# A change to a kernel

A Trainium2 kernel in raw Bass. Each change is traced through the code before it is run; then its result is given, and at the end why.

## The inputs

From the reference program:

~~~python
kernel_name = 'mk_xattn_seq_d1_seqx_r2_03d48e'
~~~

The reference program's inputs, by name, type and shape:

~~~text
x: float32 [4, 1024, 1024]
ctx_2048: float32 [4, 1601, 1024]
mask_Bx1xSxS2_ff0: float32 [4, 1, 1024, 1601]
L0_xattn_Wq: float32 [1024, 1024]
L0_xattn_bq: float32 [1024]
L0_xattn_Wk: float32 [1024, 256]
L0_xattn_bk: float32 [256]
L0_xattn_Wv: float32 [1024, 256]
L0_xattn_bv: float32 [256]
L0_xattn_Wo: float32 [1024, 1024]
L0_xattn_bo: float32 [1024]
L0_xattn_gamma: float32 [1024]
L0_xattn_beta: float32 [1024]
~~~

## The kernel

This version passes the check below. Parts that the changes do not touch are left out, as marked.

~~~python
from contextlib import ExitStack
import numpy as np
import concourse.bass as bass
from concourse import mybir
F32 = mybir.dt.float32
F32R = mybir.dt.float32r
ALU = mybir.AluOpType
ACT = mybir.ActivationFunctionType
P = 128
B, L, H = 4, 1024, 1024
S = 1601
NH, KVH, HD = 32, 8, 32
G = NH // KVH
KV = KVH * HD
KT = H // P
SCALE = float(HD) ** -0.5
EPS = 1e-6
XC = 512
NXC = B * L // XC
CC = 402
CSTART = (0, 400, 800, S - CC)
NCC = len(CSTART)
VSUB = (0, 128, 256, CC - P)
LQ = 512
NLQ = B * L // LQ
NSTEP = NLQ * KVH
ST = -(-S // P)
SLAST = S - (ST - 1) * P
STACK = 3 * HD
SHIFT = STACK + 3
OQ = 256
MT = B * L // P
FMAX = 3.0e38
FAR = 1.0e37
SPAD = 1604
HALVES = ((0, 400, 400), (800, 1202, 402))
def xattn_program(nc, x, ctx_kv, mask, wq, bq, wk, bk, wv, bv, wo, bo, gamma, beta, out):
    x_flat = x.rearrange("b l h -> (b l) h")
    ctx_flat = ctx_kv.rearrange("b s h -> (b s) h")
    mask_flat = mask.rearrange("b o l s -> (b o l) s")
    out_flat = out.rearrange("b l h -> (b l) h")
    q_dram = nc.dram_tensor("q_parts", [NLQ, KVH, 2, P, LQ], F32, kind="Internal").ap()
    k_dram = nc.dram_tensor("k_parts", [B, 2, KV, S], F32, kind="Internal").ap()
    v_dram = nc.dram_tensor("v_rows", [B * S, KV], F32, kind="Internal").ap()
    a_dram = nc.dram_tensor("attended", [NSTEP, P, LQ], F32, kind="Internal").ap()
    with ExitStack() as whole:
        ident = whole.enter_context(nc.sbuf_tensor("ident", [P, P], F32))
        mask_sum = whole.enter_context(nc.sbuf_tensor("mask_sum", [P, MT], F32))
        project(nc, x_flat, ctx_flat, mask_flat, wq, bq, wk, bk, wv, bv, q_dram, k_dram, v_dram, ident, mask_sum)
        attend(nc, mask_flat, q_dram, k_dram, v_dram, a_dram, ident, mask_sum)
        output(nc, x_flat, wo, bo, gamma, beta, a_dram, out_flat)
def project(nc, x_flat, ctx_flat, mask_flat, wq, bq, wk, bk, wv, bv, q_dram, k_dram, v_dram, ident, mask_sum):
    with ExitStack() as held:
        def sb(name, shape, dt=F32):
            return held.enter_context(nc.sbuf_tensor(name, shape, dt))
        def sem(name):
            return held.enter_context(nc.semaphore(name))
# ... lines 58 to 63 left out
        with ExitStack() as staging:
            w_raw = staging.enter_context(nc.sbuf_tensor("w_raw", [P, KT, H], F32))
            kv_raw = staging.enter_context(nc.sbuf_tensor("kv_raw", [P, 2, KT, KV], F32))
            wq_in, wk_in, wv_in, bias_in = (staging.enter_context(nc.semaphore(n)) for n in ("wq_in", "wk_in", "wv_in", "bias_in"))
            w_hi_done, w_lo_done = (staging.enter_context(nc.semaphore(n)) for n in ("w_hi_done", "w_lo_done"))
            ident_zero, ident_done = (staging.enter_context(nc.semaphore(n)) for n in ("ident_zero", "ident_done"))
# ... lines 70 to 76 left out
            def _(sp):
                sp.dma_start(w_raw[:], wq.rearrange("(t p) n -> p t n", p=P)).then_inc(wq_in, 16)
                sp.dma_start(kv_raw[:, 0], wk.rearrange("(t p) n -> p t n", p=P)).then_inc(wk_in, 16)
                sp.dma_start(kv_raw[:, 1], wv.rearrange("(t p) n -> p t n", p=P)).then_inc(wv_in, 16)
                with nc.allow_non_contiguous_dma(reason="biases by column"):
                    sp.dma_start(bq_col[:], bq.rearrange("(c p) -> p c", p=P)).then_inc(bias_in, 16)
                    sp.dma_start(bk_col[:], bk.rearrange("(c p) -> p c", p=P)).then_inc(bias_in, 16)
                sp.dma_start(bv_row[:], bv.partition_broadcast(P)).then_inc(bias_in, 16)
            @block.scalar
            def _(act):
                for raw_in, raw, hi, _ in parts:
                    act.wait_ge(raw_in, 16)
                    for t in range(KT):
                        nc.scalar.copy(hi[:, t, :], raw[:, t, :]).then_inc(w_hi_done, 1)
            @block.vector
            def _(dve):
                n = 0
                for _, raw, hi, lo in parts:
                    for t in range(KT):
                        n += 1
                        dve.wait_ge(w_hi_done, n)
                        nc.vector.tensor_tensor(lo[:, t, :], raw[:, t, :], hi[:, t, :].bitcast(F32), ALU.subtract).then_inc(w_lo_done, 1)
                dve.wait_ge(bias_in, 48)
                nc.vector.tensor_scalar(bq_scaled[:], bq_col[:], SCALE, None, ALU.mult).then_inc(w_lo_done, 1)
                dve.wait_ge(w_lo_done, 3 * KT + 1)
            @block.gpsimd
            def _(pool):
                nc.gpsimd.memset(ident[:], 0.0).then_inc(ident_zero, 1)
                pool.wait_ge(ident_zero, 1)
                nc.gpsimd.affine_select(out=ident[:], in_=ident[:], compare_op=ALU.not_equal, fill=1.0, base=0,
                                        pattern=[[-1, P]], channel_multiplier=1).then_inc(ident_done, 1)
                pool.wait_ge(ident_done, 1)
        MPC = MT // (B * NCC)
# ... lines 110 to 117 left out
        turned = [held.enter_context(nc.psum_tensor(f"turned{i}", [P, XC], F32)) for i in range(2)]
        summed = [held.enter_context(nc.psum_tensor(f"summed{i}", [P, XC], F32)) for i in range(4)]
# ... lines 120 to 134 left out
        XG, CG = KT, KV // P + len(VSUB)
        NX_SLICE, NX_SUM, NX_PART = NXC * KT, NXC * XG, NXC * XG // 2
        def slices(kind, c):
            return c * KT if kind == "x" else c * KT + NX_SLICE
        def sums(kind, c):
            return c * XG if kind == "x" else c * CG + NX_SUM
# ... lines 141 to 146 left out
        def _(sp):
            def load_x(c):
                sp.dma_start(rows[:], x_flat[bass.ds(c * XC, XC), :].rearrange("(t p) h -> p t h", p=P)).then_inc(rows_in, 16)
            load_x(0)
            with sp.Fori(1, NXC) as c:
                sp.wait_ge(turn_done, c * KT)
                load_x(c)
            with sp.Fori(0, B) as b:
                for n, start in enumerate(CSTART):
                    sp.wait_ge(turn_done, b * (NCC * KT) + (NX_SLICE + n * KT))
                    sp.dma_start(rows[:, 0:3, :], ctx_flat[bass.ds(b * S + start, 3 * P), :].rearrange("(t p) h -> p t h", p=P)).then_inc(rows_in, 16)
                    sp.dma_start(rows[0:CC - 3 * P, 3, :], ctx_flat[bass.ds(b * S + (start + 3 * P), CC - 3 * P), :]).then_inc(rows_in, 16)
# ... lines 159 to 258 left out
            def split_lo(kind, c, par):
                n0 = slices(kind, c)
                for t in range(KT):
                    dve.wait_ge(hi_done, n0 + (t + 1))
                    w = width(kind)
                    nc.vector.tensor_tensor(t_lo[par][:, t, 0:w], turned[t % 2][:, 0:w], t_hi[par][:, t, 0:w].bitcast(F32), ALU.subtract).then_inc(lo_done, 1)
# ... lines 265 to 307 left out
        def _(pool):
            for i in range(2):
                pool.sem_inc(part_free[i], 1)
                pool.sem_inc(v_free[i], 1)
            with pool.Fori(0, NXC) as c:
                for g in range(KT):
                    pool.wait_ge(part_lo, c * XG + (g + 1))
                    for n, part in enumerate((o_hi, o_lo)):
                        dst = q_dram[bass.ds(c, 1), g, n].rearrange("a p l -> (a p) l")
                        pool.dma_start(dst, part[g % 2][:].bitcast(F32)).then_inc(part_stored, 16)
                    pool.wait_ge(part_stored, c * (32 * XG) + 32 * (g + 1))
                    pool.sem_inc(part_free[g % 2], 1)
            with pool.Fori(0, B) as b:
                for n, start in enumerate(CSTART):
                    for g in range(KV // P):
                        seq = NXC * XG + n * (KV // P) + g + 1
                        pool.wait_ge(part_lo, b * (NCC * KV // P) + seq)
                        for m, part in enumerate((o_hi, o_lo)):
                            dst = k_dram[bass.ds(b, 1), m, g * P:(g + 1) * P, start:start + CC].rearrange("b p s -> (b p) s")
                            pool.dma_start(dst, part[g % 2][:, 0:CC].bitcast(F32)).then_inc(part_stored, 16)
                        pool.wait_ge(part_stored, b * (32 * NCC * KV // P) + 32 * seq)
                        pool.sem_inc(part_free[g % 2], 1)
                    for j, v0 in enumerate(VSUB):
                        pool.wait_ge(sum_read, b * (NCC * CG) + (NX_SUM + n * CG + KV // P + j + 1 + 4))
                        pool.dma_start(v_dram[bass.ds(b * S + (start + v0), P), :], v_out[j % 2][:]).then_inc(v_stored, 16)
                        pool.wait_ge(v_stored, b * (16 * NCC * len(VSUB)) + 16 * (n * len(VSUB) + j + 1))
                        pool.sem_inc(v_free[j % 2], 1)
def attend(nc, mask_flat, q_dram, k_dram, v_dram, a_dram, ident, mask_sum):
    QUAD = 4
    NQUAD = NSTEP // QUAD
    NROW = G * LQ // P
    LEAD = 5
    PACE = [n * 2 * NROW // (ST * G) for n in range(ST * G + 1)]
    LAG = 2
    POOL = (0, 1, 2, 5, 6, 7, 9, 10)
    DVE = (3, 4, 8)
    RECIP_AT, NORM_AT = 8, 12
    ADD_AT = (13, 23)
    SUMS_AT = 2
    TURN_AT = 10
    NPOOL, NDVE = len(POOL) - 1, len(DVE) - 1
    RING = 4
    QB = 4
    NLT = LQ // P
    def adds(tiles, st):
        return max(tiles.index(st), 1)
    with ExitStack() as held:
        def sb(name, shape, dt=F32):
            return held.enter_context(nc.sbuf_tensor(name, shape, dt))
        def sem(name):
            return held.enter_context(nc.semaphore(name))
        q_sb = [sb(f"q_sb{i}", [SHIFT, G, LQ], F32R) for i in range(QB)]
        k_sb = [sb(f"k_sb{i}", [SHIFT, SPAD], F32R) for i in range(QB)]
        v_sb = [sb(f"v_sb{i}", [P, ST, HD]) for i in range(QB)]
# ... lines 362 to 369 left out
        weights = [sb(f"weights{i}", [P, G, LQ]) for i in range(RING)]
        sum_pool = [sb(f"sum_pool{i}", [P, G, LQ]) for i in range(2)]
        sum_dve = [sb(f"sum_dve{i}", [P, G, LQ]) for i in range(2)]
        ones = sb("ones", [P, HD])
        mixed_sb = sb("mixed_sb", [P, LQ])
        recip = sb("recip", [P, LQ])
        attended = [sb(f"attended{i}", [P, LQ]) for i in range(2)]
        count = sb("count", [P, 1])
        flag = sb("flag", [1, 1], mybir.dt.int32)
        score = [held.enter_context(nc.psum_tensor(f"score{i}", [P, 2, 512], F32)) for i in range(2)]
        logit = [held.enter_context(nc.psum_tensor(f"logit{i}", [P, LQ], F32)) for i in range(2)]
        mixed = held.enter_context(nc.psum_tensor("mixed", [P, LQ], F32))
        denom = held.enter_context(nc.psum_tensor("denom", [P, LQ], F32))
        const_done = sem("const_done")
        count_done = sem("count_done")
        total_done = sem("count_total")
# ... lines 386 to 392 left out
        v_in = [sem(f"v_in{i}") for i in range(QB)]
# ... lines 394 to 402 left out
        exp_done = sem("exp_done")
        pool_added = sem("pool_added")
        dve_added = sem("dve_added")
        mix_done = sem("mix_done")
        mixed_copied = sem("mixed_copied")
        denom_done = sem("denom_done")
        recip_done = sem("recip_done")
        norm_done = sem("norm_done")
        stored = [sem(f"stored{i}") for i in range(2)]
        LOGITS0, MIX0, MAX0 = QB * ST * G, QB * ST, 2 * NROW
        block = held.enter_context(nc.Block())
        @block.sync
# ... lines 415 to 479 left out
        def _(pe):
# ... lines 481 to 486 left out
            def scores(quad, m, j):
                buf, k = m // NROW % QB, m % NROW
                lt, h = k // G, k % G
                if k == 0 and j == 0:
                    pe.wait_ge(qk_in[buf], quad * 96 + 96 * (m // (NROW * QUAD) + 1))
                if not (isinstance(quad, int) and quad * QUAD * NROW + m == 0):
                    pe.wait_ge(max_done, quad * (2 * QUAD * NROW) + (2 * m + j - 1 + MAX0))
                s0, s1, w = HALVES[j]
                for c, start in enumerate((s0, s1)):
                    last = nc.tensor.matmul(score[j][:, c, 0:w], q_sb[buf][0:STACK, h, lt * P:(lt + 1) * P], k_sb[buf][0:STACK, start:start + w], start=True, stop=True)
                last.then_inc(score_done, 1)
            def turn(step):
                pe.wait_ge(rest_done, step * 4 + 4)
                if not (isinstance(step, int) and step < 2):
                    pe.wait_ge(recip_done, step * NLT - NLT)
                pe.sem_inc(parts_seen, 1)
                nc.tensor.transpose(denom[0:3 * NROW, 0:P], parts[:].bitcast(F32).rearrange("p a r -> p (a r)"), ident[:]).then_inc(turn_done, 1)
            def logits(quad, s, st, h, masked):
                n = (s * ST + st) * G + h
                if st == 0 and h == 0:
                    pe.wait_ge(shift_in[s], quad * 48 + 48)
                    if masked:
                        pe.wait_ge(mask_exp_ready, quad + 1)
                if not (isinstance(quad, int) and quad == 0 and n < 2):
                    pe.wait_ge(exp_done, quad * (QUAD * ST * G) + (n - 1))
                w = min(P, S - st * P)
                keys = slice(st * P, st * P + w)
                bank = logit[h % 2]
                if masked:
                    for lt in range(NLT):
                        nc.tensor.matmul(bank[0:w, lt * P:(lt + 1) * P], mask_exp[:, lt, keys], ident[:], start=(lt == 0), stop=False, skip_group_check=True)
                nc.tensor.matmul(bank[0:w, :], k_sb[s][:, keys], q_sb[s][:, h, :], start=not masked, stop=True, skip_group_check=masked).then_inc(logit_done, 1)
            def sum_heads(out, lhs, rhs, w, start, stop):
                for h in range(G):
                    last = nc.tensor.matmul(out[h * HD:(h + 1) * HD, :], lhs, rhs[0:w, h, :], start=start, stop=stop)
                return last
            def mix(quad, tile):
                s, st = tile // ST % QUAD, tile % ST
                if st == 0:
                    pe.wait_ge(v_in[s], quad * 32 + 32)
                    if not (isinstance(quad, int) and quad * QUAD + s == 0):
                        pe.wait_ge(mixed_copied, quad * QUAD + s)
                pe.wait_ge(exp_done, quad * (QUAD * ST * G) + (tile + 1) * G)
                w = min(P, S - st * P)
                last = sum_heads(mixed, v_sb[s][0:w, st, :], weights[tile % RING], w, st == 0, st == ST - 1)
                if st >= ST - 2:
                    if st == ST - 2:
                        pe.wait_ge(turn_copied, NSTEP if isinstance(quad, int) and quad * QUAD + tile // ST == NSTEP - 1 else quad * QUAD + (tile // ST + 2))
                    last = sum_heads(denom, ones[0:w, :], weights[tile % RING], w, st == ST - 2, False)
                last.then_inc(mix_done, 1)
            def denominators(step, par):
                pe.wait_ge(dve_added, step * (NDVE * G) + NDVE * G)
                sum_heads(denom, ones[:], sum_dve[par], P, False, False)
                pe.wait_ge(pool_added, step * NPOOL + NPOOL)
                sum_heads(denom, ones[:], sum_pool[par], P, False, True).then_inc(denom_done, 1)
            def quad_steps(quad, masked, first=False, last=False):
                for s in range(QUAD):
                    for st in range(ST):
                        tile = s * ST + st
                        for h in range(G):
                            logits(quad, s, st, h, masked)
                            for k in range(PACE[st * G + h], PACE[st * G + h + 1]):
                                m = NROW * (s + 1) + LEAD + k // 2
                                if not (last and m >= QUAD * NROW):
                                    scores(quad, m, k % 2)
                            if h == 1 and not (first and tile < LAG):
                                mix(quad, tile - LAG)
                        if st == SUMS_AT and not (first and s == 0):
                            denominators(quad * QUAD + (s - 1), (s - 1) % 2)
                        if st == TURN_AT and not (last and s == QUAD - 1):
                            turn(quad * QUAD + (s + 1))
            def steps(masked):
# ... lines 559 to 565 left out
                    quad_steps(quad, masked)
                quad_steps(NQUAD - 1, masked, last=True)
                for tile in range(QUAD * ST - LAG, QUAD * ST):
                    mix(NQUAD - 1, tile)
                denominators(NSTEP - 1, 1)
            pe.wait_ge(flag_done, 1)
            any_mask = pe.value_load(flag[0:1, 0:1], min_val=0, max_val=1)
# ... lines 573 to 577 left out
        def _(dve):
            dve.sem_inc(max_done, MAX0)
            nc.vector.tensor_reduce(count[:], mask_sum[:], mybir.AxisListType.X, ALU.add).then_inc(count_done, 1)
            dve.wait_ge(total_done, 1)
            nc.vector.tensor_scalar(flag[:], denom[0:1, 0:1], 0.0, None, ALU.not_equal).then_inc(flag_done, 1)
# ... lines 583 to 599 left out
            def split(step, par):
# ... lines 601 to 609 left out
                dve.wait_ge(rest_done, step * 4 + 3)
                nc.vector.tensor_tensor(parts[:, 2, :], rest[:], parts[:, 1, :].bitcast(F32), ALU.subtract).then_inc(rest_done, 1)
            def add(quad, s, n, h):
                step, tile = quad * QUAD + s, s * ST + DVE[n + 1]
                if n == 0:
                    dve.wait_ge(denom_done, step + 1)
                    first = weights[(s * ST + DVE[0]) % RING]
                else:
                    dve.wait_ge(dve_added, step * (NDVE * G) + ((n - 1) * G + h + 1))
                    first = sum_dve[s % 2]
                dve.wait_ge(exp_done, quad * (QUAD * ST * G) + (tile * G + h + 1))
                nc.vector.tensor_tensor(sum_dve[s % 2][:, h, :], first[:, h, :], weights[tile % RING][:, h, :], ALU.add).then_inc(dve_added, 1)
            def reciprocals(step, lt):
                cols = slice(lt * P, (lt + 1) * P)
                dve.wait_ge(denom_done, step + 3)
                if not (isinstance(step, int) and step == 0):
                    dve.wait_ge(norm_done, step)
                nc.vector.reciprocal(recip[:, cols], denom[:, cols]).then_inc(recip_done, 1)
            def normalise(step, par, uses):
                dve.wait_ge(recip_done, step * NLT + NLT)
                dve.wait_ge(mixed_copied, step + 1)
                dve.wait_ge(stored[par], uses)
                nc.vector.tensor_tensor(attended[par][:], mixed_sb[:], recip[:], ALU.mult).then_inc(norm_done, 1)
            def quad_steps(quad, first=False, last=False):
                for s in range(QUAD):
                    for k in range(2 * NROW):
                        m = NROW * (s + 1) + LEAD + k // 2
                        if not (last and m >= QUAD * NROW):
                            maxima(quad, m, k % 2)
                        if k == 2 * (NROW - LEAD) - 1 and not (last and s == QUAD - 1):
                            split(quad * QUAD + (s + 1), (s + 1) % 2)
                        if not (first and s == 0):
                            if k in range(RECIP_AT, RECIP_AT + NLT):
                                reciprocals(quad * QUAD + (s - 1), k - RECIP_AT)
                            if k == NORM_AT:
                                normalise(quad * QUAD + (s - 1), (s - 1) % 2, quad * 32 + (16 * ((s - 1) // 2) + 32))
                        for n, at in enumerate(ADD_AT):
                            if k in range(at, at + G):
                                add(quad, s, n, k - at)
# ... lines 649 to 654 left out
            with dve.Fori(1, NQUAD - 1) as quad:
                quad_steps(quad)
            quad_steps(NQUAD - 1, last=True)
            for lt in range(NLT):
                reciprocals(NSTEP - 1, lt)
            normalise(NSTEP - 1, 1, 16 * (NSTEP // 2 - 1) + 32)
        @block.scalar
        def _(act):
            for i in range(2):
                act.sem_inc(stored[i], 32)
            def exponents(quad, s, st, h):
                tile = s * ST + st
                if h == 0 and not (isinstance(quad, int) and quad == 0 and tile < RING):
                    act.wait_ge(mix_done, quad * (QUAD * ST) + (tile - RING + 1 + MIX0))
                    before, old = (tile - RING) // ST, (tile - RING) % ST
                    if old in POOL:
                        act.wait_ge(pool_added, quad * (QUAD * NPOOL) + (before * NPOOL + adds(POOL, old)))
                    if old in DVE:
                        act.wait_ge(dve_added, quad * (QUAD * NDVE * G) + (before * NDVE + adds(DVE, old)) * G)
                act.wait_ge(logit_done, quad * (QUAD * ST * G) + (tile * G + h + 1 + LOGITS0))
                w = min(P, S - st * P)
                nc.scalar.activation(weights[tile % RING][0:w, h, :], logit[h % 2][0:w, :], ACT.Exp).then_inc(exp_done, 1)
            def shift(step, j, before, uses):
                act.wait_ge(turn_done, step + 1)
                if before is not None:
                    act.wait_ge(shift_in[before], uses)
                nc.scalar.copy(parts_t[:], denom[0:3 * NROW, 0:P]).then_inc(turn_copied, 1)
                act.wait_ge(turn_copied, step + 1)
                for a in range(3):
                    act.dma_start(q_sb[j][STACK + a:STACK + a + 1].bitcast(F32).rearrange("a h (t l) -> a (h t) l", l=P),
                                  parts_t[a * NROW:(a + 1) * NROW, :].bitcast(F32)).then_inc(shift_in[j], 16)
            def copy_mixed(step, tiles):
                act.wait_ge(mix_done, tiles)
                if not (isinstance(step, int) and step == 0):
                    act.wait_ge(norm_done, step)
                nc.scalar.copy(mixed_sb[:], mixed[:]).then_inc(mixed_copied, 1)
            def store(step, par):
                act.wait_ge(norm_done, step + 1)
                act.dma_start(a_dram[bass.ds(step, 1)].rearrange("a p l -> (a p) l"), attended[par][:]).then_inc(stored[par], 16)
            def quad_steps(quad, first=False, last=False):
                for s in range(QUAD):
                    for st in range(ST):
                        for h in range(G):
                            exponents(quad, s, st, h)
                        if not (first and s == 0):
                            if st == 1:
                                copy_mixed(quad * QUAD + (s - 1), quad * (QUAD * ST) + (s * ST + MIX0))
                            if st == ST - 3:
                                store(quad * QUAD + (s - 1), (s - 1) % 2)
                        if st == TURN_AT and not (last and s == QUAD - 1):
                            shift(quad * QUAD + (s + 1), (s + 1) % QB, s, quad * 48 + 48)
            shift(0, 0, None, 0)
            quad_steps(0, first=True)
            with act.Fori(1, NQUAD - 1) as quad:
                quad_steps(quad)
            quad_steps(NQUAD - 1, last=True)
            copy_mixed(NSTEP - 1, NSTEP * ST + MIX0)
            store(NSTEP - 1, 1)
            for i in range(2):
                act.wait_ge(stored[i], 32 + 16 * (NSTEP // 2))
def output(nc, x_flat, wo, bo, gamma, beta, a_dram, out_flat):
    NT = OQ // P
    NOB = B * L // OQ
    with ExitStack() as held:
        def sb(name, shape, dt=F32):
            return held.enter_context(nc.sbuf_tensor(name, shape, dt))
        def sem(name):
            return held.enter_context(nc.semaphore(name))
        wo_raw = sb("wo_raw", [P, KVH, H])
        wo_hi, wo_lo = sb("wo_hi", [P, KVH, H], F32R), sb("wo_lo", [P, KVH, H], F32R)
        bo_row, gamma_row, beta_row = sb("bo_row", [P, H]), sb("gamma_row", [P, H]), sb("beta_row", [P, H])
        a_in = [sb(f"a_in{i}", [P, KVH, OQ]) for i in range(2)]
        a_hi = [sb(f"a_hi{i}", [P, KVH, OQ], F32R) for i in range(2)]
        a_lo = [sb(f"a_lo{i}", [P, KVH, OQ], F32R) for i in range(2)]
        resid = [sb(f"resid{i}", [P, H]) for i in range(NT)]
        total = [sb(f"total{i}", [P, H]) for i in range(NT)]
# ... lines 731 to 734 left out
        acc = [held.enter_context(nc.psum_tensor(f"acc{i}", [P, 2, 512], F32)) for i in range(NT)]
        w_in, rows_in = sem("wo_in"), sem("rows_const_in")
        w_hi_done, w_lo_done = sem("wo_hi_done"), sem("wo_lo_done")
        eps_done = sem("eps_done")
        a_landed = [sem(f"a_landed{i}") for i in range(2)]
        a_hi_done, a_lo_done = sem("a_hi_done"), sem("a_lo_done")
        x_landed = [sem(f"x_landed{i}") for i in range(NT)]
        resid_done = sem("resid_done")
        proj_done = sem("proj_done")
        total_done = sem("total_done")
# ... lines 745 to 747 left out
        recip_done = sem("std_recip_done")
        scaled = sem("scaled")
        final = sem("final")
        stored = sem("out_stored")
        free = [sem(f"total_free{i}") for i in range(NT)]
        block = held.enter_context(nc.Block())
        @block.sync
        def _(sp):
            sp.dma_start(wo_raw[:], wo.rearrange("(t p) n -> p t n", p=P)).then_inc(w_in, 16)
            for row, src in ((bo_row, bo), (gamma_row, gamma), (beta_row, beta)):
                sp.dma_start(row[:], src.partition_broadcast(P)).then_inc(rows_in, 16)
            with sp.Fori(0, NOB // 2) as i:
                for j in range(2):
                    sp.wait_ge(a_lo_done, i * 2 + (j + 1))
                    sp.dma_start(a_in[j][:], a_dram[bass.ds(i * KVH, KVH), :, j * OQ:(j + 1) * OQ].rearrange("k p l -> p k l")).then_inc(a_landed[j], 16)
                    for t in range(NT):
                        sp.wait_ge(total_done, i * (2 * NT) + (j * NT + t + 1))
                        sp.dma_start(resid[t][:], x_flat[bass.ds(i * (2 * OQ) + (j * OQ + t * P), P), :]).then_inc(x_landed[t], 16)
        @block.tensor
        def _(pe):
            pe.sem_inc(proj_done, 2 * NT)
            pe.wait_ge(w_lo_done, KVH)
            with pe.Fori(0, NOB // 2) as i:
                for j in range(2):
                    pe.wait_ge(a_lo_done, i * 2 + (j + 3))
                    for t in range(NT):
                        pe.wait_ge(total_done, i * (2 * NT) + (j * NT + t + 1))
                        cols = slice(t * P, (t + 1) * P)
                        for n in range(2):
                            out_cols = slice(n * 512, (n + 1) * 512)
                            terms = [(a, w, k) for a, w in ((a_hi[j], wo_hi), (a_lo[j], wo_hi), (a_hi[j], wo_lo)) for k in range(KVH)]
                            for m, (a, w, k) in enumerate(terms):
                                last = nc.tensor.matmul(acc[t][:, n, :], a[:, k, cols], w[:, k, out_cols], start=(m == 0), stop=(m == len(terms) - 1))
                        last.then_inc(proj_done, 1)
        @block.scalar
        def _(act):
            act.wait_ge(w_in, 16)
            for k in range(KVH):
                nc.scalar.copy(wo_hi[:, k, :], wo_raw[:, k, :]).then_inc(w_hi_done, 1)
            act.wait_ge(eps_done, 1)
            def split_hi(pair, j):
                act.wait_ge(a_landed[j], pair * 16 + 16)
                act.wait_ge(proj_done, (pair * 2 + j) * NT + NT)
                nc.scalar.copy(a_hi[j][:], a_in[j][:]).then_inc(a_hi_done, 1)
            def deviations(pair, j):
                for t in range(NT):
                    act.wait_ge(chain, ((pair * 2 + j) * NT + (t + 1)) * 3)
                    nc.scalar.activation(spread[t][:, 0:1], moments[t][:, 1:2], ACT.Sqrt, bias=eps[:]).then_inc(std_done, 1)
            split_hi(0, 0)
            with act.Fori(0, NOB // 2 - 1) as i:
                split_hi(i, 1)
                deviations(i, 0)
                split_hi(i + 1, 0)
                deviations(i, 1)
            split_hi(NOB // 2 - 1, 1)
            deviations(NOB // 2 - 1, 0)
            deviations(NOB // 2 - 1, 1)
        @block.vector
        def _(dve):
            dve.sem_inc(a_lo_done, 2)
            dve.sem_inc(total_done, NT)
            for k in range(KVH):
                dve.wait_ge(w_hi_done, k + 1)
                nc.vector.tensor_tensor(wo_lo[:, k, :], wo_raw[:, k, :], wo_hi[:, k, :].bitcast(F32), ALU.subtract).then_inc(w_lo_done, 1)
            def split_lo(i, j):
                dve.wait_ge(a_hi_done, i * 2 + (j + 1))
                nc.vector.tensor_tensor(a_lo[j][:], a_in[j][:], a_hi[j][:].bitcast(F32), ALU.subtract).then_inc(a_lo_done, 1)
            def norm(i, j):
                for t in range(NT):
                    n = i * (2 * NT) + (j * NT + t)
                    dve.wait_ge(proj_done, n + (2 * NT + 1))
                    dve.wait_ge(resid_done, n + 1)
                    dve.wait_ge(free[t], i * 2 + (j + 1))
                    nc.vector.tensor_tensor(total[t][:].rearrange("p (c n) -> p c n", c=2), acc[t][:], resid[t][:].rearrange("p (c n) -> p c n", c=2), ALU.add).then_inc(total_done, 1)
                    dve.wait_ge(total_done, n + (NT + 1))
                    for c in range(2):
                        nc.vector.bn_stats(stats[t][:, c, :], total[t][:, c * 512:(c + 1) * 512]).then_inc(chain, 1)
                    dve.wait_ge(chain, n * 3 + 2)
                    dve.sem_inc(stats_seen, 1)
                    nc.vector.bn_aggr(moments[t][:], stats[t][:].rearrange("p c s -> p (c s)")).then_inc(chain, 1)
                    dve.wait_ge(std_done, n + 1)
                    nc.vector.reciprocal(spread[t][:, 1:2], spread[t][:, 0:1]).then_inc(recip_done, 1)
                    dve.wait_ge(recip_done, n + 1)
                    nc.vector.tensor_scalar(total[t][:], total[t][:], moments[t][:, 0:1], spread[t][:, 1:2], ALU.subtract, ALU.mult).then_inc(scaled, 1)
                    dve.wait_ge(scaled, n * 2 + 1)
                    nc.vector.tensor_tensor(total[t][:], total[t][:], gamma_row[:], ALU.mult).then_inc(scaled, 1)
            split_lo(0, 0)
            with dve.Fori(0, NOB // 2 - 1) as i:
                split_lo(i, 1)
                norm(i, 0)
                split_lo(i + 1, 0)
                norm(i, 1)
            split_lo(NOB // 2 - 1, 1)
            norm(NOB // 2 - 1, 0)
            norm(NOB // 2 - 1, 1)
        @block.gpsimd
        def _(pool):
            nc.gpsimd.memset(eps[:], EPS).then_inc(eps_done, 1)
            for t in range(NT):
                pool.sem_inc(free[t], 1)
            pool.wait_ge(rows_in, 48)
            def add_bias(i, j, t):
                pool.wait_ge(x_landed[t], i * 32 + (j * 16 + 16))
                nc.gpsimd.tensor_tensor(resid[t][:], resid[t][:], bo_row[:], ALU.add).then_inc(resid_done, 1)
            with pool.Fori(0, NOB // 2) as i:
                for j in range(2):
                    for t in range(NT):
                        add_bias(i, j, t)
                    for t in range(NT):
                        n = i * (2 * NT) + (j * NT + t)
                        pool.wait_ge(scaled, n * 2 + 2)
                        nc.gpsimd.tensor_tensor(total[t][:], total[t][:], beta_row[:], ALU.add).then_inc(final, 1)
                        pool.wait_ge(final, n + 1)
                        pool.dma_start(out_flat[bass.ds(i * (2 * OQ) + (j * OQ + t * P), P), :], total[t][:]).then_inc(stored, 16)
                        pool.wait_ge(stored, n * 16 + 16)
                        pool.sem_inc(free[t], 1)
_INS = ["x", "ctx_2048", "mask_Bx1xSxS2_ff0"] + ["L0_xattn_" + n for n in ("Wq", "bq", "Wk", "bk", "Wv", "bv", "Wo", "bo", "gamma", "beta")]
def kernel(**inputs):
# ... lines 866 to 869 left out
    for name in _INS:
        a = np.ascontiguousarray(inputs[name])
        arrays[f"in_{name}"] = a
        args.append(nc.dram_tensor(f"in_{name}", a.shape, mybir.dt.from_np(a.dtype), kind="ExternalInput").ap())
    out = nc.dram_tensor("out", (B, L, H), F32, kind="ExternalOutput").ap()
# ... lines 875 to 878 left out
~~~

## The check

Each version is built for the chip and then run in the instruction-level simulator with its race detector on. The run must end, and the outputs must be finite and agree with the reference within bounds. A version can fail by a data race, a semaphore race, a deadlock, NaN or inf, wrong values, a read of memory that it has not written, or a refusal by the build. The simulator fills memory that was never written with NaN and refuses most reads of bytes that still belong to an earlier tile.

## Change 1, to the kernel above

~~~diff
--- before.py
+++ after.py
@@ -42,13 +42,15 @@
     q_dram = nc.dram_tensor("q_parts", [NLQ, KVH, 2, P, LQ], F32, kind="Internal").ap()
     k_dram = nc.dram_tensor("k_parts", [B, 2, KV, S], F32, kind="Internal").ap()
     v_dram = nc.dram_tensor("v_rows", [B * S, KV], F32, kind="Internal").ap()
-    a_dram = nc.dram_tensor("attended", [NSTEP, P, LQ], F32, kind="Internal").ap()
+    a_dram = nc.dram_tensor("weighted", [NSTEP, P, LQ], F32, kind="Internal").ap()
+    d_dram = nc.dram_tensor("denominators", [NSTEP, G, LQ], F32, kind="Internal").ap()
+    r_dram = nc.dram_tensor("reciprocals", [NSTEP, G, LQ], F32, kind="Internal").ap()
     with ExitStack() as whole:
         ident = whole.enter_context(nc.sbuf_tensor("ident", [P, P], F32))
         mask_sum = whole.enter_context(nc.sbuf_tensor("mask_sum", [P, MT], F32))
         project(nc, x_flat, ctx_flat, mask_flat, wq, bq, wk, bk, wv, bv, q_dram, k_dram, v_dram, ident, mask_sum)
-        attend(nc, mask_flat, q_dram, k_dram, v_dram, a_dram, ident, mask_sum)
-        output(nc, x_flat, wo, bo, gamma, beta, a_dram, out_flat)
+        attend(nc, mask_flat, q_dram, k_dram, v_dram, a_dram, d_dram, ident, mask_sum)
+        output(nc, x_flat, wo, bo, gamma, beta, a_dram, d_dram, r_dram, out_flat)
 def project(nc, x_flat, ctx_flat, mask_flat, wq, bq, wk, bk, wv, bv, q_dram, k_dram, v_dram, ident, mask_sum):
     with ExitStack() as held:
         def sb(name, shape, dt=F32):
@@ -332,18 +334,18 @@
                         pool.dma_start(v_dram[bass.ds(b * S + (start + v0), P), :], v_out[j % 2][:]).then_inc(v_stored, 16)
                         pool.wait_ge(v_stored, b * (16 * NCC * len(VSUB)) + 16 * (n * len(VSUB) + j + 1))
                         pool.sem_inc(v_free[j % 2], 1)
-def attend(nc, mask_flat, q_dram, k_dram, v_dram, a_dram, ident, mask_sum):
+def attend(nc, mask_flat, q_dram, k_dram, v_dram, a_dram, d_dram, ident, mask_sum):
     QUAD = 4
     NQUAD = NSTEP // QUAD
     NROW = G * LQ // P
     LEAD = 5
-    PACE = [n * 2 * NROW // (ST * G) for n in range(ST * G + 1)]
+    PACE = [(0, 1, 0, 1 + st % 2) for st in range(ST)]
     LAG = 2
     POOL = (0, 1, 2, 5, 6, 7, 9, 10)
     DVE = (3, 4, 8)
-    RECIP_AT, NORM_AT = 8, 12
     ADD_AT = (13, 23)
     SUMS_AT = 2
+    MIXED_AT, DENOM_AT = 1, 3
     TURN_AT = 10
     NPOOL, NDVE = len(POOL) - 1, len(DVE) - 1
     RING = 4
@@ -371,9 +373,8 @@
         sum_pool = [sb(f"sum_pool{i}", [P, G, LQ]) for i in range(2)]
         sum_dve = [sb(f"sum_dve{i}", [P, G, LQ]) for i in range(2)]
         ones = sb("ones", [P, HD])
-        mixed_sb = sb("mixed_sb", [P, LQ])
-        recip = sb("recip", [P, LQ])
-        attended = [sb(f"attended{i}", [P, LQ]) for i in range(2)]
+        mixed_sb = [sb(f"mixed_sb{i}", [P, LQ]) for i in range(2)]
+        denom_sb = [sb(f"denom_sb{i}", [P, LQ]) for i in range(2)]
         count = sb("count", [P, 1])
         flag = sb("flag", [1, 1], mybir.dt.int32)
         score = [held.enter_context(nc.psum_tensor(f"score{i}", [P, 2, 512], F32)) for i in range(2)]
@@ -406,9 +407,9 @@
         mix_done = sem("mix_done")
         mixed_copied = sem("mixed_copied")
         denom_done = sem("denom_done")
-        recip_done = sem("recip_done")
-        norm_done = sem("norm_done")
-        stored = [sem(f"stored{i}") for i in range(2)]
+        denom_copied = sem("denom_copied")
+        mixed_stored = [sem(f"mixed_stored{i}") for i in range(2)]
+        denom_stored = [sem(f"denom_stored{i}") for i in range(2)]
         LOGITS0, MIX0, MAX0 = QB * ST * G, QB * ST, 2 * NROW
         block = held.enter_context(nc.Block())
         @block.sync
@@ -498,7 +499,7 @@
             def turn(step):
                 pe.wait_ge(rest_done, step * 4 + 4)
                 if not (isinstance(step, int) and step < 2):
-                    pe.wait_ge(recip_done, step * NLT - NLT)
+                    pe.wait_ge(denom_copied, step - 1)
                 pe.sem_inc(parts_seen, 1)
                 nc.tensor.transpose(denom[0:3 * NROW, 0:P], parts[:].bitcast(F32).rearrange("p a r -> p (a r)"), ident[:]).then_inc(turn_done, 1)
             def logits(quad, s, st, h, masked):
@@ -516,24 +517,26 @@
                     for lt in range(NLT):
                         nc.tensor.matmul(bank[0:w, lt * P:(lt + 1) * P], mask_exp[:, lt, keys], ident[:], start=(lt == 0), stop=False, skip_group_check=True)
                 nc.tensor.matmul(bank[0:w, :], k_sb[s][:, keys], q_sb[s][:, h, :], start=not masked, stop=True, skip_group_check=masked).then_inc(logit_done, 1)
-            def sum_heads(out, lhs, rhs, w, start, stop):
+            def sum_heads(out, lhs, rhs, w, start, stop, a=0, b=LQ):
                 for h in range(G):
-                    last = nc.tensor.matmul(out[h * HD:(h + 1) * HD, :], lhs, rhs[0:w, h, :], start=start, stop=stop)
+                    last = nc.tensor.matmul(out[h * HD:(h + 1) * HD, a:b], lhs, rhs[0:w, h, a:b], start=start, stop=stop, skip_group_check=b - a < LQ)
                 return last
-            def mix(quad, tile):
+            def mix(quad, tile, half):
                 s, st = tile // ST % QUAD, tile % ST
-                if st == 0:
-                    pe.wait_ge(v_in[s], quad * 32 + 32)
-                    if not (isinstance(quad, int) and quad * QUAD + s == 0):
-                        pe.wait_ge(mixed_copied, quad * QUAD + s)
-                pe.wait_ge(exp_done, quad * (QUAD * ST * G) + (tile + 1) * G)
+                if half == 0:
+                    if st == 0:
+                        pe.wait_ge(v_in[s], quad * 32 + 32)
+                        if not (isinstance(quad, int) and quad * QUAD + s == 0):
+                            pe.wait_ge(mixed_copied, quad * QUAD + s)
+                    pe.wait_ge(exp_done, quad * (QUAD * ST * G) + (tile + 1) * G)
                 w = min(P, S - st * P)
-                last = sum_heads(mixed, v_sb[s][0:w, st, :], weights[tile % RING], w, st == 0, st == ST - 1)
-                if st >= ST - 2:
+                last = sum_heads(mixed, v_sb[s][0:w, st, :], weights[tile % RING], w, st == 0, st == ST - 1, half * LQ // 2, (half + 1) * LQ // 2)
+                if half == 1:
                     if st == ST - 2:
                         pe.wait_ge(turn_copied, NSTEP if isinstance(quad, int) and quad * QUAD + tile // ST == NSTEP - 1 else quad * QUAD + (tile // ST + 2))
-                    last = sum_heads(denom, ones[0:w, :], weights[tile % RING], w, st == ST - 2, False)
-                last.then_inc(mix_done, 1)
+                    if st >= ST - 2:
+                        last = sum_heads(denom, ones[0:w, :], weights[tile % RING], w, st == ST - 2, False)
+                    last.then_inc(mix_done, 1)
             def denominators(step, par):
                 pe.wait_ge(dve_added, step * (NDVE * G) + NDVE * G)
                 sum_heads(denom, ones[:], sum_dve[par], P, False, False)
@@ -541,16 +544,18 @@
                 sum_heads(denom, ones[:], sum_pool[par], P, False, True).then_inc(denom_done, 1)
             def quad_steps(quad, masked, first=False, last=False):
                 for s in range(QUAD):
+                    k = 0
                     for st in range(ST):
                         tile = s * ST + st
                         for h in range(G):
                             logits(quad, s, st, h, masked)
-                            for k in range(PACE[st * G + h], PACE[st * G + h + 1]):
+                            for _ in range(PACE[st][h]):
                                 m = NROW * (s + 1) + LEAD + k // 2
                                 if not (last and m >= QUAD * NROW):
                                     scores(quad, m, k % 2)
-                            if h == 1 and not (first and tile < LAG):
-                                mix(quad, tile - LAG)
+                                k += 1
+                            if h % 2 == 0 and not (first and tile < LAG):
+                                mix(quad, tile - LAG, h // 2)
                         if st == SUMS_AT and not (first and s == 0):
                             denominators(quad * QUAD + (s - 1), (s - 1) % 2)
                         if st == TURN_AT and not (last and s == QUAD - 1):
@@ -566,7 +571,8 @@
                     quad_steps(quad, masked)
                 quad_steps(NQUAD - 1, masked, last=True)
                 for tile in range(QUAD * ST - LAG, QUAD * ST):
-                    mix(NQUAD - 1, tile)
+                    for half in range(2):
+                        mix(NQUAD - 1, tile, half)
                 denominators(NSTEP - 1, 1)
             pe.wait_ge(flag_done, 1)
             any_mask = pe.value_load(flag[0:1, 0:1], min_val=0, max_val=1)
@@ -619,17 +625,6 @@
                     first = sum_dve[s % 2]
                 dve.wait_ge(exp_done, quad * (QUAD * ST * G) + (tile * G + h + 1))
                 nc.vector.tensor_tensor(sum_dve[s % 2][:, h, :], first[:, h, :], weights[tile % RING][:, h, :], ALU.add).then_inc(dve_added, 1)
-            def reciprocals(step, lt):
-                cols = slice(lt * P, (lt + 1) * P)
-                dve.wait_ge(denom_done, step + 3)
-                if not (isinstance(step, int) and step == 0):
-                    dve.wait_ge(norm_done, step)
-                nc.vector.reciprocal(recip[:, cols], denom[:, cols]).then_inc(recip_done, 1)
-            def normalise(step, par, uses):
-                dve.wait_ge(recip_done, step * NLT + NLT)
-                dve.wait_ge(mixed_copied, step + 1)
-                dve.wait_ge(stored[par], uses)
-                nc.vector.tensor_tensor(attended[par][:], mixed_sb[:], recip[:], ALU.mult).then_inc(norm_done, 1)
             def quad_steps(quad, first=False, last=False):
                 for s in range(QUAD):
                     for k in range(2 * NROW):
@@ -638,11 +633,6 @@
                             maxima(quad, m, k % 2)
                         if k == 2 * (NROW - LEAD) - 1 and not (last and s == QUAD - 1):
                             split(quad * QUAD + (s + 1), (s + 1) % 2)
-                        if not (first and s == 0):
-                            if k in range(RECIP_AT, RECIP_AT + NLT):
-                                reciprocals(quad * QUAD + (s - 1), k - RECIP_AT)
-                            if k == NORM_AT:
-                                normalise(quad * QUAD + (s - 1), (s - 1) % 2, quad * 32 + (16 * ((s - 1) // 2) + 32))
                         for n, at in enumerate(ADD_AT):
                             if k in range(at, at + G):
                                 add(quad, s, n, k - at)
@@ -655,13 +645,11 @@
             with dve.Fori(1, NQUAD - 1) as quad:
                 quad_steps(quad)
             quad_steps(NQUAD - 1, last=True)
-            for lt in range(NLT):
-                reciprocals(NSTEP - 1, lt)
-            normalise(NSTEP - 1, 1, 16 * (NSTEP // 2 - 1) + 32)
         @block.scalar
         def _(act):
             for i in range(2):
-                act.sem_inc(stored[i], 32)
+                act.sem_inc(mixed_stored[i], 16)
+                act.sem_inc(denom_stored[i], 16)
             def exponents(quad, s, st, h):
                 tile = s * ST + st
                 if h == 0 and not (isinstance(quad, int) and quad == 0 and tile < RING):
@@ -683,24 +671,30 @@
                 for a in range(3):
                     act.dma_start(q_sb[j][STACK + a:STACK + a + 1].bitcast(F32).rearrange("a h (t l) -> a (h t) l", l=P),
                                   parts_t[a * NROW:(a + 1) * NROW, :].bitcast(F32)).then_inc(shift_in[j], 16)
-            def copy_mixed(step, tiles):
-                act.wait_ge(mix_done, tiles)
-                if not (isinstance(step, int) and step == 0):
-                    act.wait_ge(norm_done, step)
-                nc.scalar.copy(mixed_sb[:], mixed[:]).then_inc(mixed_copied, 1)
-            def store(step, par):
-                act.wait_ge(norm_done, step + 1)
-                act.dma_start(a_dram[bass.ds(step, 1)].rearrange("a p l -> (a p) l"), attended[par][:]).then_inc(stored[par], 16)
+            def put_mixed(quad, s):
+                step, par = quad * QUAD + s, s % 2
+                act.wait_ge(mix_done, quad * (QUAD * ST) + ((s + 1) * ST + MIX0))
+                act.wait_ge(mixed_stored[par], quad * 32 + (16 * (s // 2) + 16))
+                nc.scalar.copy(mixed_sb[par][:], mixed[:]).then_inc(mixed_copied, 1)
+                act.wait_ge(mixed_copied, step + 1)
+                act.dma_start(a_dram[bass.ds(step, 1)].rearrange("a p l -> (a p) l"), mixed_sb[par][:]).then_inc(mixed_stored[par], 16)
+            def put_denominators(quad, s):
+                step, par = quad * QUAD + s, s % 2
+                act.wait_ge(denom_done, step + 3)
+                act.wait_ge(denom_stored[par], quad * 32 + (16 * (s // 2) + 16))
+                nc.scalar.copy(denom_sb[par][:], denom[:]).then_inc(denom_copied, 1)
+                act.wait_ge(denom_copied, step + 1)
+                act.dma_start(d_dram[bass.ds(step, 1)].rearrange("a h l -> (a h) l"), denom_sb[par][0:P:HD, :]).then_inc(denom_stored[par], 16)
             def quad_steps(quad, first=False, last=False):
                 for s in range(QUAD):
                     for st in range(ST):
                         for h in range(G):
                             exponents(quad, s, st, h)
                         if not (first and s == 0):
-                            if st == 1:
-                                copy_mixed(quad * QUAD + (s - 1), quad * (QUAD * ST) + (s * ST + MIX0))
-                            if st == ST - 3:
-                                store(quad * QUAD + (s - 1), (s - 1) % 2)
+                            if st == MIXED_AT:
+                                put_mixed(quad, s - 1)
+                            if st == DENOM_AT:
+                                put_denominators(quad, s - 1)
                         if st == TURN_AT and not (last and s == QUAD - 1):
                             shift(quad * QUAD + (s + 1), (s + 1) % QB, s, quad * 48 + 48)
             shift(0, 0, None, 0)
@@ -708,11 +702,12 @@
             with act.Fori(1, NQUAD - 1) as quad:
                 quad_steps(quad)
             quad_steps(NQUAD - 1, last=True)
-            copy_mixed(NSTEP - 1, NSTEP * ST + MIX0)
-            store(NSTEP - 1, 1)
+            put_mixed(NQUAD - 1, QUAD - 1)
+            put_denominators(NQUAD - 1, QUAD - 1)
             for i in range(2):
-                act.wait_ge(stored[i], 32 + 16 * (NSTEP // 2))
-def output(nc, x_flat, wo, bo, gamma, beta, a_dram, out_flat):
+                act.wait_ge(mixed_stored[i], 16 + 16 * (NSTEP // 2))
+                act.wait_ge(denom_stored[i], 16 + 16 * (NSTEP // 2))
+def output(nc, x_flat, wo, bo, gamma, beta, a_dram, d_dram, r_dram, out_flat):
     NT = OQ // P
     NOB = B * L // OQ
     with ExitStack() as held:
@@ -724,6 +719,8 @@
         wo_hi, wo_lo = sb("wo_hi", [P, KVH, H], F32R), sb("wo_lo", [P, KVH, H], F32R)
         bo_row, gamma_row, beta_row = sb("bo_row", [P, H]), sb("gamma_row", [P, H]), sb("beta_row", [P, H])
         a_in = [sb(f"a_in{i}", [P, KVH, OQ]) for i in range(2)]
+        r_in = [sb(f"r_in{i}", [P, KVH, OQ]) for i in range(2)]
+        dens = sb("dens", [P, NSTEP * G * LQ // P])
         a_hi = [sb(f"a_hi{i}", [P, KVH, OQ], F32R) for i in range(2)]
         a_lo = [sb(f"a_lo{i}", [P, KVH, OQ], F32R) for i in range(2)]
         resid = [sb(f"resid{i}", [P, H]) for i in range(NT)]
@@ -736,7 +733,9 @@
         w_in, rows_in = sem("wo_in"), sem("rows_const_in")
         w_hi_done, w_lo_done = sem("wo_hi_done"), sem("wo_lo_done")
         eps_done = sem("eps_done")
+        dens_in, dens_recip, dens_out = sem("dens_in"), sem("dens_recip"), sem("dens_out")
         a_landed = [sem(f"a_landed{i}") for i in range(2)]
+        normed_done = sem("normed_done")
         a_hi_done, a_lo_done = sem("a_hi_done"), sem("a_lo_done")
         x_landed = [sem(f"x_landed{i}") for i in range(NT)]
         resid_done = sem("resid_done")
@@ -753,16 +752,31 @@
         block = held.enter_context(nc.Block())
         @block.sync
         def _(sp):
+            sp.dma_start(dens[:], d_dram.rearrange("a h l -> (a h l)").rearrange("(p n) -> p n", p=P)).then_inc(dens_in, 16)
             sp.dma_start(wo_raw[:], wo.rearrange("(t p) n -> p t n", p=P)).then_inc(w_in, 16)
             for row, src in ((bo_row, bo), (gamma_row, gamma), (beta_row, beta)):
                 sp.dma_start(row[:], src.partition_broadcast(P)).then_inc(rows_in, 16)
-            with sp.Fori(0, NOB // 2) as i:
+            sp.wait_ge(dens_recip, 1)
+            sp.dma_start(r_dram.rearrange("a h l -> (a h l)").rearrange("(p n) -> p n", p=P), dens[:]).then_inc(dens_out, 16)
+            sp.wait_ge(dens_out, 16)
+            def load_block(i, j):
+                sp.wait_ge(a_lo_done, i * 2 + (j + 1))
+                cols = slice(j * OQ, (j + 1) * OQ)
+                sp.dma_start(a_in[j][:], a_dram[bass.ds(i * KVH, KVH), :, cols].rearrange("k p l -> p k l")).then_inc(a_landed[j], 16)
+                for h in range(G):
+                    sp.dma_start(r_in[j][h * HD:(h + 1) * HD], r_dram[bass.ds(i * KVH, KVH), h, cols].partition_broadcast(HD)).then_inc(a_landed[j], 16)
+            def load_x(i, j):
+                for t in range(NT):
+                    sp.wait_ge(total_done, i * (2 * NT) + (j * NT + t + 1))
+                    sp.dma_start(resid[t][:], x_flat[bass.ds(i * (2 * OQ) + (j * OQ + t * P), P), :]).then_inc(x_landed[t], 16)
+            for j in range(2):
+                load_block(0, j)
+            with sp.Fori(0, NOB // 2 - 1) as i:
                 for j in range(2):
-                    sp.wait_ge(a_lo_done, i * 2 + (j + 1))
-                    sp.dma_start(a_in[j][:], a_dram[bass.ds(i * KVH, KVH), :, j * OQ:(j + 1) * OQ].rearrange("k p l -> p k l")).then_inc(a_landed[j], 16)
-                    for t in range(NT):
-                        sp.wait_ge(total_done, i * (2 * NT) + (j * NT + t + 1))
-                        sp.dma_start(resid[t][:], x_flat[bass.ds(i * (2 * OQ) + (j * OQ + t * P), P), :]).then_inc(x_landed[t], 16)
+                    load_x(i, j)
+                    load_block(i + 1, j)
+            for j in range(2):
+                load_x(NOB // 2 - 1, j)
         @block.tensor
         def _(pe):
             pe.sem_inc(proj_done, 2 * NT)
@@ -786,7 +800,7 @@
                 nc.scalar.copy(wo_hi[:, k, :], wo_raw[:, k, :]).then_inc(w_hi_done, 1)
             act.wait_ge(eps_done, 1)
             def split_hi(pair, j):
-                act.wait_ge(a_landed[j], pair * 16 + 16)
+                act.wait_ge(normed_done, pair * 2 + (j + 1))
                 act.wait_ge(proj_done, (pair * 2 + j) * NT + NT)
                 nc.scalar.copy(a_hi[j][:], a_in[j][:]).then_inc(a_hi_done, 1)
             def deviations(pair, j):
@@ -806,9 +820,14 @@
         def _(dve):
             dve.sem_inc(a_lo_done, 2)
             dve.sem_inc(total_done, NT)
+            dve.wait_ge(dens_in, 16)
+            nc.vector.reciprocal(dens[:], dens[:]).then_inc(dens_recip, 1)
             for k in range(KVH):
                 dve.wait_ge(w_hi_done, k + 1)
                 nc.vector.tensor_tensor(wo_lo[:, k, :], wo_raw[:, k, :], wo_hi[:, k, :].bitcast(F32), ALU.subtract).then_inc(w_lo_done, 1)
+            def normalise(i, j):
+                dve.wait_ge(a_landed[j], i * (16 + 16 * G) + (16 + 16 * G))
+                nc.vector.tensor_tensor(a_in[j][:], a_in[j][:], r_in[j][:], ALU.mult).then_inc(normed_done, 1)
             def split_lo(i, j):
                 dve.wait_ge(a_hi_done, i * 2 + (j + 1))
                 nc.vector.tensor_tensor(a_lo[j][:], a_in[j][:], a_hi[j][:].bitcast(F32), ALU.subtract).then_inc(a_lo_done, 1)
@@ -831,11 +850,15 @@
                     nc.vector.tensor_scalar(total[t][:], total[t][:], moments[t][:, 0:1], spread[t][:, 1:2], ALU.subtract, ALU.mult).then_inc(scaled, 1)
                     dve.wait_ge(scaled, n * 2 + 1)
                     nc.vector.tensor_tensor(total[t][:], total[t][:], gamma_row[:], ALU.mult).then_inc(scaled, 1)
+            normalise(0, 0)
+            normalise(0, 1)
             split_lo(0, 0)
             with dve.Fori(0, NOB // 2 - 1) as i:
                 split_lo(i, 1)
+                normalise(i + 1, 0)
                 norm(i, 0)
                 split_lo(i + 1, 0)
+                normalise(i + 1, 1)
                 norm(i, 1)
             split_lo(NOB // 2 - 1, 1)
             norm(NOB // 2 - 1, 0)
~~~

### Trace

1. The hunks, in order.
   - Top level: `a_dram` becomes "weighted"; `d_dram` and `r_dram` [64, 4, 512] are added.
   - `attend` constants: `PACE` becomes a per-tile table; `MIXED_AT` and `DENOM_AT` are new.
   - SBUF: `mixed_sb` and `denom_sb` pairs replace `mixed_sb`, `recip` and `attended`.
   - Semaphores: `denom_copied`, `mixed_stored`, `denom_stored` replace `recip_done`, `norm_done`, `stored`.
   - `turn`: waits on `denom_copied`.
   - `sum_heads`, `mix`: gain a column range and a `half`; bank `mixed` is written in two column halves.
   - `quad_steps` on TensorE: new score pacing, `mix` at h = 0 and 2; the tail is doubled.
   - VectorE: `reciprocals` and `normalise` leave `attend`.
   - ScalarE: `put_mixed` and `put_denominators` replace `copy_mixed` and `store`.
   - `output`: `r_in`, `dens`, new semaphores, reordered sync loads, `normalise` on VectorE.

2. Pacing. NROW = 16, ST = 13. Even `st` gives 0+1+0+1 = 2 scores, odd gives 3: 7*2 + 6*3 = 32 = 2*NROW, so no score is lost.
   - Can DVE adds be starved? Exponents of st 7 reuse the tile of st 3 and need G adds (k = 13..16), hence 17 scores; 4*2 + 3*3 = 17 are out by the end of st 6.
   - Exponents of st 12 need k = 26, hence 27 scores; 30 are out by the end of st 11.
   - `turn` at st 10 needs `split` after k = 21, hence 22 scores; 27 are out.
   No starvation appears here.

3. `denom` ordering. `put_denominators` waits `denom_done, step + 3`, the same count the removed `reciprocals` used. For steps 0 to 61 the next overwrite of that bank is `turn(step + 2)`, which waits `denom_copied, step - 1` with its own step, that is step + 1 copies: steps 0..step are out. ScalarE reaches st 3 before `shift` at st 10, and TensorE issues `denominators` at st 2, so neither waits on the other in a ring. The denominators of the last step are issued after the tail mixes, and the last `put_denominators` follows. Closed by the `turn` wait for steps 0 to 61; for step 62 the tail's `mix` waits `exp_done` of exponents that ScalarE issues after that copy.

4. Store counts. `mixed_stored[par]` starts at 16. With s = -1 the wait is 32q + 16*(-1) + 16 = 32q; earlier uses of parity 1 number 2q - 1, giving 16 + 16(2q - 1) = 32q, full count. The end wait is 16 + 16*32 = 528, all 32 stores per parity. `put_mixed` waits `mix_done` at MIX0 + (s + 1)*ST, reached by the mix issued at st 1, h = 2 of the next step; exponents of st 1, h = 3 do not need anything that waits for this `put_mixed`. The copy and its DMA are separated by `mixed_copied, step + 1`. `denom_sb` follows the same counts, and `denom_sb[par][0:P:HD, :]` takes rows 0, 32, 64, 96 through dim 0.

5. The halved `mix`. Bank `mixed` is [128, 512] fp32, 2 KiB per partition: one bank. The changed line is `last = sum_heads(mixed, ..., st == 0, st == ST - 1, half * LQ // 2, (half + 1) * LQ // 2)`, and each half passes `start = (st == 0)`. Do both halves keep their partial sums? The Trainium skill's page on PSUM states that a first-in-group matmul clears the written bits of the whole 2 KiB bank over the 32-partition quadrants it writes, not merely its columns, and that a later non-first matmul overwrites where the bit is clear.
   Run step 0, head 0 (partitions 0..31):
   - tile 0, half 0, start True: columns 0..255 receive tile 0, bits set.
   - tile 0, half 1, start True: bits of columns 0..511 cleared, then 256..511 receive tile 0 with bits set. Columns 0..255 keep data, bits clear.
   - tile 1, half 0, start False: columns 0..255 have clear bits, so tile 1 overwrites tile 0.
   - tile 1, half 1, start False: columns 256..511 accumulate.
   - tiles 2..12 accumulate in both halves.
   Heads 1..3 occupy quadrants 1..3 and undergo the same sequence. Thus columns 0..255 hold tiles 1..12 only, and 128 of 1601 keys are missing.

6. Does anything restore the bits or save tile 0? Between half 0 and half 1 of a tile lie `logits` and one `scores`, in other banks. Nothing copies `mixed` before tile 12. `skip_group_check=b - a < LQ` is True for the halves, so the group check does not speak up. By contrast, the masked `logits` writes four column ranges of one bank with `start=(lt == 0)` only, which avoids this clearing. The suspicion stands, for every one of the 64 steps; middle step 30 and last step 63 run the same code.

7. Does the denominator lose the same tile, hiding the loss? `denom` is summed at full width, with one start at st 11 per quadrant, followed by st 12, `sum_dve` and `sum_pool`. Tile 0 is in `POOL` and stays in. So queries 0..255 of each 512-row block get a numerator short of tile 0 over a full denominator: finite and wrong. Nothing unwritten is read and no access is unordered.

8. `output` space, per partition: `wo_raw`, `wo_hi`, `wo_lo` 96 KiB; three rows 12; `a_in`, `a_hi`, `a_lo` 48; `r_in` 16; `dens` 4; `resid` and `total` 16; about 1 for `ident` and `mask_sum`: about 193 KiB of roughly 208, with lines 731 to 734 left out. No pressure is shown.

9. `output` ordering. `dens` is loaded, inverted in place after `dens_in, 16`, stored after `dens_recip, 1`, and `sp.wait_ge(dens_out, 16)` precedes every read of `r_dram`. `a_landed[j]` rises by 80 per trip and `normalise` waits 80(i + 1). `load_block(i + 1, j)` waits `a_lo_done` 2i + j + 3, which is the initial 2 plus split (i, j), so no reader of `a_in[j]` remains. `split_hi` waits `normed_done` 2*pair + j + 1, matching the order of normalises.

10. Can the sync queue block? `load_block(1, 0)` is issued before `load_x(0, 1)`, which needs `total_done` 3 from `norm(0, 0)`; DVE runs `normalise(1, 0)` first and its data is already requested. `normalise(1, 1)` comes after `norm(0, 0)`, and `load_block(1, 1)` needs a_lo_done 4, from `split_lo(0, 1)`, earlier still. The queues advance. The broadcast reads `r_dram[..., h, cols]` as [32, 8, 256] into `r_in` rows h*32.., matching the row layout of `a_in`.

11. Ranking. The only fault met is in step 5, certain on every schedule: the second half's start clears the first half's bits, so about 8 % of the keys vanish from half the attended columns. It should survive the projection as a visible error, though the residual and layer norm dilute it and the check's bounds are not shown. The forecast is finite, wrong values.

Verdict before the run: it gives wrong values (chance of passing: 6 in 100).

### Result

The version passed the check.

## Why change 1 passed

A near version deadlocked:

~~~text
DeadlockException: Deadlock detected!
simulate(): machine quiescent with 43 timeline(s) still parked — deadlock:
  core 0 I-21874: parked on SemWait { wait: SyncWait { sync_type: semaphore, id: 188, ant_name: Some("total_done"), wait_mode: sem_ge_reg, wait_value: None, wait_reg: Some("PE_tmp_21871") }, receive_overhead_ns: 29 }
~~~

From that version to this one:

~~~diff
--- before.py
+++ after.py
@@ -760,14 +760,22 @@
             sp.dma_start(r_dram.rearrange("a h l -> (a h l)").rearrange("(p n) -> p n", p=P), dens[:]).then_inc(dens_out, 16)
             sp.wait_ge(dens_out, 16)
-            with sp.Fori(0, NOB // 2) as i:
+            def load_block(i, j):
+                sp.wait_ge(a_lo_done, i * 2 + (j + 1))
+                cols = slice(j * OQ, (j + 1) * OQ)
+                sp.dma_start(a_in[j][:], a_dram[bass.ds(i * KVH, KVH), :, cols].rearrange("k p l -> p k l")).then_inc(a_landed[j], 16)
+                for h in range(G):
+                    sp.dma_start(r_in[j][h * HD:(h + 1) * HD], r_dram[bass.ds(i * KVH, KVH), h, cols].partition_broadcast(HD)).then_inc(a_landed[j], 16)
+            def load_x(i, j):
+                for t in range(NT):
+                    sp.wait_ge(total_done, i * (2 * NT) + (j * NT + t + 1))
+                    sp.dma_start(resid[t][:], x_flat[bass.ds(i * (2 * OQ) + (j * OQ + t * P), P), :]).then_inc(x_landed[t], 16)
+            for j in range(2):
+                load_block(0, j)
+            with sp.Fori(0, NOB // 2 - 1) as i:
                 for j in range(2):
-                    sp.wait_ge(a_lo_done, i * 2 + (j + 1))
-                    sp.dma_start(a_in[j][:], a_dram[bass.ds(i * KVH, KVH), :, j * OQ:(j + 1) * OQ].rearrange("k p l -> p k l")).then_inc(a_landed[j], 16)
-                    for h in range(G):
-                        src = r_dram[bass.ds(i * KVH, KVH), h, j * OQ:(j + 1) * OQ].partition_broadcast(HD)
-                        sp.dma_start(r_in[j][h * HD:(h + 1) * HD], src).then_inc(a_landed[j], 16)
-                    for t in range(NT):
-                        sp.wait_ge(total_done, i * (2 * NT) + (j * NT + t + 1))
-                        sp.dma_start(resid[t][:], x_flat[bass.ds(i * (2 * OQ) + (j * OQ + t * P), P), :]).then_inc(x_landed[t], 16)
+                    load_x(i, j)
+                    load_block(i + 1, j)
+            for j in range(2):
+                load_x(NOB // 2 - 1, j)
         @block.tensor
         def _(pe):
~~~

The easiest place to break is the sync queue in `output`. VectorE runs `normalise(i + 1, 0)` before `norm(i, 0)`, so block (1, 0) must be loaded before any sync wait that needs `norm(0, 0)`.

The near version's loop issued the block (0, 1) loads, then waited for `total_done` 3 before loading `resid[0]`, and only in the next trip loaded block (1, 0). `total_done` starts at 2, and 3 comes from `norm(0, 0)`, queued behind `normalise(1, 0)`, which waits for `a_landed[0]` to reach 160. That is a cycle. The message names a TensorE wait on `total_done`, likely the wait for 3 at i = 0, j = 1, t = 0; the sync/VectorE pair is not named.

Here `load_block(i + 1, j)` follows `load_x(i, j)`. `load_x(0, 0)` needs 1 and 2, present at the start; `load_block(1, 0)` needs `a_lo_done` 3, from `split_lo(0, 0)`. `load_x(0, 1)` comes later, and `load_block(1, 1)` is needed only after `norm(0, 0)`. The deciding rule, that each engine's waits block its later instructions, is read from the code and fits the message.

The pass does not settle the halved `mix` on a chip.

The trace in hindsight. Steps 5 and 11 carried the wrong verdict. Step 5 took `st == 0` on both halves of `mixed` to clear the whole bank, as the Trainium skill's PSUM page measures on trn2. By that page, columns 0..255 lose tile 0 on a chip; no chip run is shown.

Step 11 sized the loss in keys, about 8 % of them in half the columns, and named the dilution and the unseen bounds, but forecast wrong values without estimating the error left in the output. Two explanations of the pass remain: the simulator clears less than the page says, in which case the two disagree, or the loss (128 of 1601 keys in half the columns) falls within the bounds after averaging, residual and layer norm. The run does not choose between them. The printed code shows averaging over 1601 keys and the residual sum before layer norm, which should have lowered the certainty.

Step 10 did visit the near version's fault and closed it correctly with the order of `load_block(1, 0)` and `load_x(0, 1)`.

To carry over. When a normalise step moves ahead of the previous block's work on one queue, check that its loads precede every wait that needs that work. For a second start in one PSUM bank, keep the chip finding separate from whether the test's bounds would show it.
